# A change to a kernel

A Trainium2 kernel in raw Bass. Each change is traced through the code before it is run; then its result is given, and at the end why.

## The inputs

From the reference program:

~~~python
kernel_name = 'mk_adj_resnorm_d2_adj_r2_86e014'
~~~

The reference program's inputs, by name, type and shape:

~~~text
x: float32 [16, 512, 256]
adj: int32 [16, 512, 512]
L0_gnn_attn_w: float32 [3, 512]
L0_gnn_attn_b: float32 [3]
L0_gnn_W1: float32 [3, 256, 1024]
L0_gnn_b1: float32 [3, 1024]
L0_gnn_W2: float32 [3, 1024, 256]
L0_gnn_b2: float32 [3, 256]
L0_gnn_g1: float32 [3, 256]
L0_gnn_beta1: float32 [3, 256]
L0_gnn_g2: float32 [3, 256]
L0_gnn_beta2: float32 [3, 256]
L1_gnn_W: float32 [256, 256]
L1_gnn_a: float32 [512, 1]
~~~

## The kernel

This version passes the check below.

~~~python
import concourse.bass as bass
from concourse import mybir
from contextlib import ExitStack
B, N, D, F = 16, 512, 256, 1024
FFN_LAYERS = 3
LAST = FFN_LAYERS
LAYERS = FFN_LAYERS + 1
P = 128
NT = N // P
DT = D // P
FT = F // P
EPS = 1e-5
SLOPE = 0.2
MASKED = 9e15
TOP = 16
STREAMS = LAYERS
ORDER = (2, 1, 0, 3)
ROUNDS = B + LAYERS - 1
SLOTS = ROUNDS * LAYERS
BODY = STREAMS * LAYERS
FIRST_STEP = -3
LOOP_FIRST = (LAYERS - 1) * LAYERS + 1
LOOP_COUNT = (SLOTS - LAYERS * (LAYERS - 1) - 3 - LOOP_FIRST) // BODY
def slot(j):
    if not 0 <= j < SLOTS:
        return None
    layer = ORDER[j % LAYERS]
    b = j // LAYERS - layer
    return (layer, b) if 0 <= b < B else None
def is_ffn(j):
    return slot(j) is not None and slot(j)[0] < FFN_LAYERS
def is_last(j):
    return slot(j) is not None and slot(j)[0] == LAST
def is_skip(j):
    return slot(j) is not None and slot(j)[0] == FFN_LAYERS - 1
def is_first(j):
    return slot(j) is not None and slot(j)[0] == 0
def is_any(j):
    return slot(j) is not None
def before(kind, j):
    return sum(1 for m in range(max(0, min(j, SLOTS))) if kind(m))
class Step:
    def __init__(self, k, turn=None):
        self.k, self.turn = k, turn
    def count(self, kind, j, per, extra=0):
        c = per * before(kind, j) + extra
        if self.turn is None:
            return c
        return self.turn * (per * (before(kind, LOOP_FIRST + BODY) - before(kind, LOOP_FIRST))) + c
    def batch(self, j):
        b = slot(j)[1]
        return b if self.turn is None else self.turn * STREAMS + b
def run_steps(engine, step):
    for k in range(FIRST_STEP, LOOP_FIRST):
        step(Step(k))
    with engine.Fori(0, LOOP_COUNT) as turn:
        for k in range(LOOP_FIRST, LOOP_FIRST + BODY):
            step(Step(k, turn))
    for k in range(LOOP_FIRST + LOOP_COUNT * BODY, SLOTS + 1):
        step(Step(k))
def gnn_kernel(nc, x, adj, attn_w, attn_b, W1, b1, W2, b2, g1, beta1, g2, beta2, W, a, out):
    f32, f32r, bf16, i32 = (mybir.dt.float32, mybir.dt.float32r, mybir.dt.bfloat16, mybir.dt.int32)
    ALU = mybir.AluOpType
    ACT = mybir.ActivationFunctionType
    x_v = x.rearrange("b (t p) d -> b p t d", p=P)
    out_v = out.rearrange("b (t p) d -> b p t d", p=P)
    adj_v = adj.rearrange("b (t p) j -> b t p j", p=P)
    ctx = ExitStack()
    with ctx:
        def sb(name, shape, dt=f32):
            return ctx.enter_context(nc.sbuf_tensor(name, shape, dt))
        def bank(name):
            return ctx.enter_context(nc.psum_tensor(name, [P, 512], f32))
        def sem(name):
            return ctx.enter_context(nc.semaphore(name))
        w1h = sb("w1h", [P, FFN_LAYERS, DT, F], f32r)
        w1l = sb("w1l", [P, FFN_LAYERS, DT, F], f32r)
        w2h = sb("w2h", [P, FFN_LAYERS, FT, D], f32r)
        w2l = sb("w2l", [P, FFN_LAYERS, FT, D], f32r)
        wg = sb("wg", [P, DT, D])
        attn_b_w = sb("attn_b_w", [P, FFN_LAYERS, 2, D])
        a_b = sb("a_b", [P, 2, D])
        b2_b = sb("b2_b", [P, FFN_LAYERS, D])
        g1_b = sb("g1_b", [P, FFN_LAYERS, D])
        beta1_b = sb("beta1_b", [P, FFN_LAYERS, D])
        g2_b = sb("g2_b", [P, FFN_LAYERS, D])
        beta2_b = sb("beta2_b", [P, FFN_LAYERS, D])
        attn_bias = sb("attn_bias", [P, FFN_LAYERS])
        b1_col = sb("b1_col", [P, FFN_LAYERS * FT])
        ident = sb("ident", [P, P])
        minus_half = sb("minus_half", [P, NT])
        waited = sb("waited", [P, NT])
        feat = [sb(f"feat{q}", [P, NT, D]) for q in range(STREAMS)]
        mask = [sb(f"mask{q}", [P, NT, N], bf16) for q in range(STREAMS)]
        adj_in = sb("adj_in", [P, N // 2], i32)
        x_again = sb("x_again", [P, NT, D])
        wh = sb("wh", [P, NT, D])
        prob = [sb(f"prob{i}", [P, NT, N]) for i in range(2)]
        small = sb("small", [P, N])
        relu = sb("relu", [P, N])
        hid = [sb(f"hid{i}", [P, NT, D]) for i in range(2)]
        hTh = sb("hTh", [P, DT, N], f32r)
        hTl = sb("hTl", [P, DT, N], f32r)
        gh = sb("gh", [P, 2, N], f32r)
        gl = sb("gl", [P, 2, N], f32r)
        dot = sb("dot", [P, 2, 2, NT])
        source = sb("source", [P, 2, NT])
        carrier = sb("carrier", [P, NT])
        low = sb("low", [P, 2, NT])
        den = sb("den", [P, 2, NT])
        rden = sb("rden", [P, NT])
        top = sb("top", [P, 2, TOP])
        stats = {n: sb(f"stats_{n}", [P, NT, 6]) for n in ("att", "fin", "ffn", "skip")}
        mom = {n: sb(f"mom_{n}", [P, NT, 2]) for n in ("att", "fin", "ffn", "skip")}
        veps = {n: sb(f"veps_{n}", [P, NT]) for n in ("att", "fin", "ffn", "skip")}
        rstd = {n: sb(f"rstd_{n}", [P, NT]) for n in ("att", "fin", "ffn", "skip")}
        tb = [bank(f"tb{i}") for i in range(2)]
        fb = [bank(f"fb{i}") for i in range(2)]
        yb = [bank(f"yb{i}") for i in range(2)]
        ab = [bank(f"ab{i}") for i in range(2)]
        sj = tb[0]
        consts_loaded = sem("consts_loaded")
        ident_ready = sem("ident_ready")
        weights_in = [sem(f"weights_in{i}") for i in range(2)]
        weights_hi = sem("weights_hi")
        weights_lo = sem("weights_lo")
        x_loaded = sem("x_loaded")
        adj_loaded = sem("adj_loaded")
        diag_loaded = sem("diag_loaded")
        again_loaded = sem("again_loaded")
        stored = sem("stored")
        hT_out = sem("hT_out")
        pT_out = sem("pT_out")
        agg_out = sem("agg_out")
        sj_out = sem("sj_out")
        up_out = sem("up_out")
        down_out = sem("down_out")
        xT_out = sem("xT_out")
        wh_out = sem("wh_out")
        hTh_done = sem("hTh_done")
        pT_copied = sem("pT_copied")
        small_done = sem("small_done")
        relu_done = sem("relu_done")
        exp_done = sem("exp_done")
        gelu_done = sem("gelu_done")
        xT_copied = sem("xT_copied")
        wh_copied = sem("wh_copied")
        elu_exp = sem("elu_exp")
        hTl_done = sem("hTl_done")
        gl_done = sem("gl_done")
        dots_done = sem("dots_done")
        masked_done = sem("masked_done")
        cut_done = sem("cut_done")
        elu_in = sem("elu_in")
        ab_read = sem("ab_read")
        att_var = sem("att_var")
        att_norm = sem("att_norm")
        fin_sum = sem("fin_sum")
        fin_var = sem("fin_var")
        fin_norm = sem("fin_norm")
        ffn_sum = sem("ffn_sum")
        ffn_var = sem("ffn_var")
        ffn_norm = sem("ffn_norm")
        skip_sum = sem("skip_sum")
        skip_var = sem("skip_var")
        skip_norm = sem("skip_norm")
        mask_made = sem("mask_made")
        diag_made = sem("diag_made")
        bias_made = sem("bias_made")
        plus_b2 = sem("plus_b2")
        att_rstd = sem("att_rstd")
        fin_rstd = sem("fin_rstd")
        ffn_rstd = sem("ffn_rstd")
        skip_rstd = sem("skip_rstd")
        def stream(j):
            return slot(j)[1] % STREAMS
        chunks = []
        for l in range(FFN_LAYERS):
            for d in range(DT):
                chunks.append((W1[l].rearrange("(d p) n -> p d n", p=P)[:, d, :],
                               w1h[:, l, d, :], w1l[:, l, d, :]))
            for h in range(2):
                rows = slice(h * FT // 2, (h + 1) * FT // 2)
                chunks.append((W2[l].rearrange("(f p) n -> p f n", p=P)[:, rows, :],
                               w2h[:, l, rows, :].rearrange("p f n -> p (f n)"),
                               w2l[:, l, rows, :].rearrange("p f n -> p (f n)")))
        def staged(c):
            return hid[c % 2][:, :, :].rearrange("p t d -> p (t d)")
        def load_views():
            yield wg[:, :, :], W.rearrange("(d p) n -> p d n", p=P)
            yield attn_b_w[:, :, :, :].rearrange("p l s d -> p (l s d)"), attn_w.rearrange("l d -> (l d)")
            yield a_b[:, :, :].rearrange("p s d -> p (s d)"), a.rearrange("d o -> (d o)")
            for dst, src in ((b2_b, b2), (g1_b, g1), (beta1_b, beta1), (g2_b, g2), (beta2_b, beta2)):
                yield dst[:, :, :].rearrange("p l d -> p (l d)"), src.rearrange("l d -> (l d)")
            yield attn_bias[:, :], attn_b
        N_CONSTS = 10
        block = ctx.enter_context(nc.Block())
        @block.sync
        def _(sp):
            for n, (dst, src) in enumerate(load_views()):
                if n:
                    src = src.partition_broadcast(P)
                sp.dma_start(dst, src).then_inc(consts_loaded, 16)
            with nc.allow_non_contiguous_dma(reason="one small load of a bias, turned"):
                sp.dma_start(b1_col[:, :], b1.rearrange("l (f p) -> p (l f)", p=P)).then_inc(consts_loaded, 16)
            for c, (src, hi, lo) in enumerate(chunks):
                if c >= 2:
                    sp.wait_ge(weights_lo, c - 1)
                dst = staged(c)
                if len(src.shape) == 3:
                    dst = dst.rearrange("p (f n) -> p f n", n=D)
                sp.dma_start(dst, src).then_inc(weights_in[c % 2], 16)
            def step(s):
                k = s.k
                if is_skip(k):
                    if before(is_skip, k):
                        sp.wait_ge(skip_sum, s.count(is_skip, k, 1))
                    sp.dma_start(x_again[:, :, :], x_v[s.batch(k)]).then_inc(again_loaded, 16)
                j = k + 3
                if is_first(j):
                    for u in range(2 * NT):
                        if u == 0 and before(is_last, j):
                            sp.wait_ge(diag_made, s.count(is_last, j, NT))
                        elif u or before(is_first, j):
                            sp.wait_ge(mask_made, s.count(is_first, j, 2 * NT, u))
                        cols = slice(u % 2 * (N // 2), (u % 2 + 1) * (N // 2))
                        sp.dma_start(adj_in[:, :], adj_v[s.batch(j), u // 2][:, cols]).then_inc(adj_loaded, 16)
                    if is_last(k):
                        sp.wait_ge(fin_sum, s.count(is_last, k + 1, 1))
                    sp.dma_start(feat[stream(j)][:, :, :], x_v[s.batch(j)]).then_inc(x_loaded, 16)
                if is_last(j):
                    for t in range(NT):
                        if t == 0 and is_first(j - 1):
                            sp.wait_ge(mask_made, s.count(is_first, j, 2 * NT))
                        else:
                            sp.wait_ge(diag_made, s.count(is_last, j, NT, t))
                        sp.dma_start(adj_in[:, 0:P], adj_v[s.batch(j), t][:, t * P:(t + 1) * P])\
                          .then_inc(diag_loaded, 16)
                if is_last(k - 1):
                    sp.wait_ge(fin_norm, s.count(is_last, k, 1))
                    sp.dma_start(out_v[s.batch(k - 1)], hid[(k - 1) % 2][:, :, :]).then_inc(stored, 16)
            run_steps(sp, step)
            sp.wait_ge(stored, 16 * B)
        @block.gpsimd
        def _(pool):
            g = nc.gpsimd
            g.memset(ident[:, :], 0.0).then_inc(ident_ready, 1)
            g.memset(minus_half[:, :], -0.5).then_inc(ident_ready, 1)
            pool.wait_ge(ident_ready, 2)
            g.affine_select(out=ident[:, :], in_=ident[:, :], compare_op=ALU.not_equal, fill=1.0,
                            base=0, pattern=[[-1, P]], channel_multiplier=1).then_inc(ident_ready, 1)
            pool.wait_ge(ident_ready, 3)
            pool.wait_ge(consts_loaded, 16 * N_CONSTS)
            def power(kind):
                return g.tensor_tensor(rstd[kind][:, :], veps[kind][:, :], minus_half[:, :], ALU.pow)
            def may_wait():
                g.tensor_tensor(waited[:, :], minus_half[:, :], minus_half[:, :], ALU.mult)
                pool.drain()
            def make_mask(s, j, u):
                q, t, h = stream(j), u // 2, u % 2
                pool.wait_ge(adj_loaded, s.count(is_first, j, 16 * 2 * NT, 16 * u + 16))
                may_wait()
                half = mask[q][:, t, h * (N // 2):(h + 1) * (N // 2)]
                made = g.tensor_scalar(half, adj_in[:, :], 0.0, -MASKED, ALU.is_le, ALU.mult)
                if t * P // (N // 2) == h:
                    pool.drain()
                    diag = mask[q][:, t, t * P:(t + 1) * P]
                    made = g.affine_select(out=diag, in_=diag, compare_op=ALU.not_equal, fill=0.0, base=0,
                                           pattern=[[-1, P]], channel_multiplier=1)
                made.then_inc(mask_made, 1)
            def make_diagonal(s, j, t):
                pool.wait_ge(diag_loaded, s.count(is_last, j, 16 * NT, 16 * t + 16))
                may_wait()
                g.tensor_scalar(mask[stream(j)][:, t, t * P:(t + 1) * P], adj_in[:, 0:P], 0.0, -MASKED,
                                ALU.is_le, ALU.mult).then_inc(diag_made, 1)
            def masks(s, j, t):
                if is_first(j):
                    make_mask(s, j, 2 * t)
                    make_mask(s, j, 2 * t + 1)
                if is_last(j):
                    make_diagonal(s, j, t)
            def score_bias(s, j, t):
                if t == 0:
                    pool.wait_ge(small_done, s.count(is_any, j + 1, 1))
                    pool.wait_ge(mask_made, s.count(is_first, j + 1, 2 * NT))
                    if before(is_last, j + 1):
                        pool.wait_ge(diag_made, s.count(is_last, j + 1, NT))
                g.tensor_tensor(prob[j % 2][:, t, :], small[:, :], mask[stream(j)][:, t, :], ALU.add)\
                 .then_inc(bias_made, 1)
            def step(s):
                k = s.k
                if is_ffn(k):
                    l = slot(k)[0]
                    pool.wait_ge(hT_out, s.count(is_ffn, k + 1, DT))
                    h = hid[k % 2][:, :, :]
                    bias = b2_b[:, l:l + 1, :].to_broadcast([P, NT, D])
                    g.tensor_tensor(h, h, bias, ALU.add).then_inc(plus_b2, 1)
                masks(s, k + 3, 0)
                masks(s, k + 3, 1)
                if is_skip(k - 1):
                    pool.wait_ge(skip_var, s.count(is_skip, k, 1))
                    power("skip").then_inc(skip_rstd, 1)
                masks(s, k + 3, 2)
                if is_any(k + 2):
                    score_bias(s, k + 2, 0)
                    score_bias(s, k + 2, 1)
                if is_ffn(k + 1):
                    pool.wait_ge(att_var, s.count(is_ffn, k + 2, 1))
                    power("att").then_inc(att_rstd, 1)
                if is_any(k + 2):
                    score_bias(s, k + 2, 2)
                    score_bias(s, k + 2, 3)
                if is_last(k):
                    pool.wait_ge(fin_var, s.count(is_last, k + 1, 1))
                    power("fin").then_inc(fin_rstd, 1)
                if is_ffn(k):
                    pool.wait_ge(ffn_var, s.count(is_ffn, k + 1, 1))
                    power("ffn").then_inc(ffn_rstd, 1)
                masks(s, k + 3, 3)
            run_steps(pool, step)
        @block.scalar
        def _(act):
            ac = nc.scalar
            for c, (src, hi, lo) in enumerate(chunks):
                act.wait_ge(weights_in[c % 2], 16 * (c // 2 + 1))
                ac.activation(hi, staged(c), ACT.Copy).then_inc(weights_hi, 1)
            act.wait_ge(consts_loaded, 16 * N_CONSTS)
            def exponentials(s, j, t):
                act.wait_ge(masked_done, s.count(is_any, j, NT, t + 1))
                p = prob[j % 2][:, t, :]
                ac.activation(p, p, ACT.Exp, bias=low[:, j % 2, t:t + 1], scale=-1.0,
                              accum_out=den[:, j % 2, t:t + 1]).then_inc(exp_done, 1)
            def copy_pT(s, j, t):
                act.wait_ge(pT_out, s.count(is_any, j, NT, t + 1))
                bank = tb[1] if is_last(j) else tb[t % 2]
                ac.activation(prob[j % 2][:, t, :], bank[:, :], ACT.Copy).then_inc(pT_copied, 1)
            def source_scores(s, j, t):
                if t == 0:
                    act.wait_ge(sj_out, s.count(is_any, j + 1, 1))
                    if before(is_any, j):
                        act.wait_ge(bias_made, s.count(is_any, j, NT))
                    ac.activation(small[:, :], sj[:, :], ACT.Copy, scale=SLOPE).then_inc(small_done, 1)
                if before(is_any, j) or t:
                    act.wait_ge(masked_done, s.count(is_any, j, NT, t))
                ac.activation(relu[:, :], sj[:, :], ACT.Relu, bias=source[:, j % 2, t:t + 1], scale=1.0 - SLOPE)\
                  .then_inc(relu_done, 1)
            def step(s):
                k = s.k
                for t in range(NT):
                    if is_any(k + 1):
                        exponentials(s, k + 1, t)
                    if is_ffn(k) and t in (1, 2):
                        d = t - 1
                        act.wait_ge(hT_out, s.count(is_ffn, k, DT, d + 1))
                        ac.activation(hTh[:, d, :], tb[d][:, :], ACT.Copy).then_inc(hTh_done, 1)
                if is_last(k):
                    act.wait_ge(elu_in, s.count(is_last, k + 1, 1))
                    ac.activation(wh[:, :, :], wh[:, :, :], ACT.Exp).then_inc(elu_exp, 1)
                for f in range(FT):
                    if is_ffn(k):
                        l = slot(k)[0]
                        act.wait_ge(up_out, s.count(is_ffn, k, FT, f + 1))
                        if f >= 2:
                            act.wait_ge(down_out, s.count(is_ffn, k, FT, f - 1))
                        b = b1_col[:, l * FT + f:l * FT + f + 1]
                        ac.activation(gh[:, f % 2, :], fb[f % 2][:, :], ACT.Gelu, bias=b)
                        ac.activation(fb[f % 2][:, :], fb[f % 2][:, :], ACT.Gelu, bias=b).then_inc(gelu_done, 1)
                    if is_last(k + 1):
                        if f == 6:
                            copy_pT(s, k + 1, 0)
                        if f >= 4 and is_any(k + 2):
                            source_scores(s, k + 2, f - 4)
                        if f == 7:
                            for t in range(1, NT):
                                copy_pT(s, k + 1, t)
                    else:
                        if is_any(k + 1) and 2 <= f <= 4:
                            if f == 2:
                                copy_pT(s, k + 1, 0)
                            copy_pT(s, k + 1, f - 1)
                        if f >= 4 and is_any(k + 2):
                            source_scores(s, k + 2, f - 4)
                j = k + 3
                if is_last(j):
                    for d in range(DT):
                        act.wait_ge(xT_out, s.count(is_last, j, DT, d + 1))
                        ac.activation(prob[j % 2][:, d, :], tb[d][:, :], ACT.Copy).then_inc(xT_copied, 1)
                    if before(is_last, j):
                        act.wait_ge(fin_sum, s.count(is_last, j, 1))
                    for h in range(2):
                        act.wait_ge(wh_out, s.count(is_last, j, 2, h + 1))
                        rows = wh[:, 2 * h:2 * h + 2, :].rearrange("p t d -> p (t d)")
                        ac.activation(rows, ab[h][:, :], ACT.Copy).then_inc(wh_copied, 1)
            run_steps(act, step)
        @block.vector
        def _(dve):
            v = nc.vector
            for c, (src, hi, lo) in enumerate(chunks):
                dve.wait_ge(weights_hi, c + 1)
                v.tensor_tensor(lo, staged(c), hi.bitcast(f32), ALU.subtract).then_inc(weights_lo, 1)
            dve.wait_ge(consts_loaded, 16 * N_CONSTS)
            def moments(kind, rows, done):
                dve.drain()
                for t in range(NT):
                    v.bn_aggr(mom[kind][:, t, :], stats[kind][:, t, :])
                dve.drain()
                v.tensor_scalar(veps[kind][:, :], mom[kind][:, :, 1], EPS, None, ALU.add).then_inc(done, 1)
            def variance(kind, rows, done):
                dve.drain()
                for t in range(NT):
                    v.bn_stats(stats[kind][:, t, :], rows[:, t, :])
                moments(kind, rows, done)
            def centre(kind, rows, gamma):
                for t in range(NT):
                    v.scalar_tensor_tensor(out=rows[:, t, :], in0=rows[:, t, :], scalar=mom[kind][:, t, 0:1],
                                           in1=gamma, op0=ALU.subtract, op1=ALU.mult)
                dve.drain()
            def scale(kind, rows, dst, beta, done):
                for t in range(NT):
                    last = v.scalar_tensor_tensor(out=dst[:, t, :], in0=rows[:, t, :], scalar=rstd[kind][:, t:t + 1],
                                                  in1=beta, op0=ALU.mult, op1=ALU.add)
                last.then_inc(done, 1)
            def normalise(kind, rows, done):
                for t in range(NT):
                    last = v.tensor_scalar(rows[:, t, :], rows[:, t, :], mom[kind][:, t, 0:1],
                                           rstd[kind][:, t:t + 1], ALU.subtract, ALU.mult)
                last.then_inc(done, 1)
            def cut(s, j, t):
                p, rest = prob[j % 2][:, t, :], ab[1][:, :]
                dve.wait_ge(exp_done, s.count(is_any, j, NT, t + 1))
                v.tensor_copy(carrier[:, t:t + 1], minus_half[:, t:t + 1])
                v.max(top[:, t % 2, 0:8], p)
                dve.drain()
                v.match_replace(rest, top[:, t % 2, 0:8], p, -1.0)
                dve.drain()
                v.max(top[:, t % 2, 8:16], rest)
                dve.drain()
                v.scalar_tensor_tensor(out=p, in0=p, scalar=top[:, t % 2, TOP - 1:TOP], in1=p,
                                       op0=ALU.is_ge, op1=ALU.mult).then_inc(cut_done, 1)
            def masked_scores(s, j, t):
                dve.wait_ge(relu_done, s.count(is_any, j, NT, t + 1))
                dve.wait_ge(bias_made, s.count(is_any, j, NT, t + 1))
                v.tensor_copy(carrier[:, t:t + 1], minus_half[:, t:t + 1])
                p = prob[j % 2][:, t, :]
                v.tensor_tensor_reduce(out=p, in0=p, in1=relu[:, :], scale=-1.0, scalar=3e38, op0=ALU.add,
                                       op1=ALU.min, accum_out=low[:, j % 2, t:t + 1]).then_inc(masked_done, 1)
            def dots(s, j, n):
                l = slot(j)[0]
                if l == LAST:
                    rows, vec = wh, a_b[:, n, :]
                    dve.wait_ge(wh_copied, s.count(is_last, j + 1, 2))
                else:
                    rows, vec = feat[stream(j)], attn_b_w[:, l, n, :]
                    if l == 0:
                        dve.wait_ge(x_loaded, s.count(is_first, j + 1, 16))
                for t in range(NT):
                    v.tensor_tensor_reduce(out=prob[j % 2][:, 2 * n + t // 2, t % 2 * D:(t % 2 + 1) * D],
                                           in0=rows[:, t, :], in1=vec, scale=1.0, scalar=0.0, op0=ALU.mult,
                                           op1=ALU.add, accum_out=dot[:, j % 2, n, t:t + 1])
                if n == 1:
                    dve.drain()
                    bias = 0.0 if l == LAST else attn_bias[:, l:l + 1]
                    v.tensor_scalar(source[:, j % 2, :], dot[:, j % 2, 0, :], bias, 1.0 - SLOPE,
                                    ALU.add, ALU.mult).then_inc(dots_done, 1)
            def attended(s, j, h):
                q, rows = stream(j), hid[j % 2]
                if h == 0:
                    dve.drain()
                    if is_last(j - 2) or is_last(j) and not is_any(j - 2) and before(is_last, j):
                        dve.wait_ge(stored, s.count(is_last, j, 16))
                    dve.wait_ge(exp_done, s.count(is_any, j + 1, NT))
                    v.reciprocal(rden[:, :], den[:, j % 2, :])
                    dve.drain()
                dve.wait_ge(agg_out, s.count(is_any, j, NT, 2 * h + 2))
                for t in (2 * h, 2 * h + 1):
                    got = ab[h][:, (t % 2) * D:(t % 2 + 1) * D]
                    if is_last(j):
                        last = v.tensor_scalar(rows[:, t, :], got, rden[:, t:t + 1], None, ALU.mult)
                    else:
                        last = v.scalar_tensor_tensor(out=rows[:, t, :], in0=got, scalar=rden[:, t:t + 1],
                                                      in1=feat[q][:, t, :], op0=ALU.mult, op1=ALU.add)
                last.then_inc(ab_read, 1)
                if not is_last(j):
                    dve.drain()
                    for t in (2 * h, 2 * h + 1):
                        v.bn_stats(stats["att"][:, t, :], rows[:, t, :])
            def step(s):
                k = s.k
                if is_ffn(k):
                    for d in range(DT):
                        dve.wait_ge(hTh_done, s.count(is_ffn, k, DT, d + 1))
                        v.tensor_tensor(hTl[:, d, :], tb[d][:, :], hTh[:, d, :].bitcast(f32), ALU.subtract)\
                         .then_inc(hTl_done, 1)
                if is_last(k):
                    attended(s, k, 0)
                    attended(s, k, 1)
                    dve.drain()
                    v.tensor_scalar(wh[:, :, :], hid[k % 2][:, :, :], 0.0, None, ALU.min).then_inc(elu_in, 1)
                if is_ffn(k - 1):
                    l, q, h = slot(k - 1)[0], stream(k - 1), hid[(k - 1) % 2]
                    centre("ffn", h, g2_b[:, l, :])
                    dve.wait_ge(ffn_rstd, s.count(is_ffn, k, 1))
                    scale("ffn", h, feat[q], beta2_b[:, l, :], ffn_norm)
                    dve.drain()
                if is_skip(k - 1):
                    dve.wait_ge(again_loaded, s.count(is_skip, k, 16))
                    v.tensor_tensor(feat[q][:, :, :], feat[q][:, :, :], x_again[:, :, :], ALU.add)\
                     .then_inc(skip_sum, 1)
                    variance("skip", feat[q], skip_var)
                if is_last(k - 1):
                    dve.wait_ge(fin_rstd, s.count(is_last, k, 1))
                    normalise("fin", hid[(k - 1) % 2], fin_norm)
                for f in range(FT):
                    if is_ffn(k):
                        dve.wait_ge(gelu_done, s.count(is_ffn, k, FT, f + 1))
                        v.tensor_tensor(gl[:, f % 2, :], fb[f % 2][:, :], gh[:, f % 2, :].bitcast(f32), ALU.subtract)\
                         .then_inc(gl_done, 1)
                    if f < 2 and is_any(k + 2):
                        dots(s, k + 2, f)
                    if f == 2 and is_skip(k - 1):
                        dve.wait_ge(skip_rstd, s.count(is_skip, k, 1))
                        normalise("skip", feat[q], skip_norm)
                    if is_last(k + 1) and 2 <= f < 6:
                        cut(s, k + 1, f - 2)
                    if is_ffn(k + 1):
                        l1, h1 = slot(k + 1)[0], hid[(k + 1) % 2]
                        if f == 3:
                            attended(s, k + 1, 0)
                        if f == 5:
                            attended(s, k + 1, 1)
                            moments("att", h1, att_var)
                        if f == 6:
                            centre("att", h1, g1_b[:, l1, :])
                        if f == 7:
                            dve.wait_ge(att_rstd, s.count(is_ffn, k + 2, 1))
                            scale("att", h1, h1, beta1_b[:, l1, :], att_norm)
                    if f >= 4 and is_any(k + 2):
                        masked_scores(s, k + 2, f - 4)
                if is_last(k):
                    h = hid[k % 2]
                    dve.wait_ge(elu_exp, s.count(is_last, k + 1, 1))
                    v.scalar_tensor_tensor(out=wh[:, :, :], in0=wh[:, :, :], scalar=-1.0,
                                           in1=feat[stream(k)][:, :, :], op0=ALU.add, op1=ALU.add)
                    dve.drain()
                    v.scalar_tensor_tensor(out=h[:, :, :], in0=h[:, :, :], scalar=0.0, in1=wh[:, :, :],
                                           op0=ALU.max, op1=ALU.add).then_inc(fin_sum, 1)
                    variance("fin", h, fin_var)
                if is_ffn(k):
                    h = hid[k % 2]
                    dve.wait_ge(down_out, s.count(is_ffn, k + 1, FT))
                    dve.wait_ge(plus_b2, s.count(is_ffn, k + 1, 1))
                    for i in range(2):
                        rows = h[:, 2 * i:2 * i + 2, :].rearrange("p t d -> p (t d)")
                        last = v.tensor_tensor(rows, yb[i][:, :], rows, ALU.add)
                    last.then_inc(ffn_sum, 1)
                    variance("ffn", h, ffn_var)
            run_steps(dve, step)
        @block.tensor
        def _(pe):
            te = nc.tensor
            pe.wait_ge(ident_ready, 3)
            pe.wait_ge(consts_loaded, 16 * N_CONSTS)
            pe.wait_ge(weights_lo, len(chunks))
            def transpose4(dst, tiles):
                for n, tile in enumerate(tiles):
                    last = te.transpose(dst[:, n * P:(n + 1) * P], tile, ident[:, :])
                return last
            def targets(s, j):
                pe.wait_ge(dots_done, s.count(is_any, j + 1, 1))
                if is_last(j - 1) and is_ffn(j - 2):
                    pe.wait_ge(hTh_done, s.count(is_ffn, j - 2, DT, 1))
                    pe.wait_ge(hTl_done, s.count(is_ffn, j - 2, DT, 1))
                if is_ffn(j - 1):
                    pe.wait_ge(pT_copied, s.count(is_any, j - 1, NT, 3))
                if before(is_any, j):
                    pe.wait_ge(relu_done, s.count(is_any, j, NT))
                if before(is_last, j + 1):
                    pe.wait_ge(xT_copied, s.count(is_last, j + 1, DT))
                transpose4(sj, [dot[:, j % 2, 1, t:t + 1].to_broadcast([P, P]) for t in range(NT)])\
                    .then_inc(sj_out, 1)
            def turn(s, j, t):
                k = j - 1
                if is_last(j):
                    pe.wait_ge(cut_done, s.count(is_last, j, NT, t + 1))
                else:
                    pe.wait_ge(exp_done, s.count(is_any, j, NT, t + 1))
                b = 1 if is_last(j) else t % 2
                if t == b and not is_last(j):
                    if is_ffn(k):
                        pe.wait_ge(hTh_done, s.count(is_ffn, k, DT, b + 1))
                        pe.wait_ge(hTl_done, s.count(is_ffn, k, DT, b + 1))
                    elif before(is_any, j):
                        pe.wait_ge(relu_done, s.count(is_any, j + 1, NT))
                        pe.wait_ge(pT_copied, s.count(is_any, j, NT))
                elif is_last(j):
                    if t:
                        pe.wait_ge(pT_copied, s.count(is_any, j, NT, t))
                    elif is_ffn(k):
                        pe.wait_ge(hTh_done, s.count(is_ffn, k, DT, b + 1))
                        pe.wait_ge(hTl_done, s.count(is_ffn, k, DT, b + 1))
                else:
                    pe.wait_ge(pT_copied, s.count(is_any, j, NT, t - 1))
                if t < 2 and before(is_last, j + 2):
                    pe.wait_ge(xT_copied, s.count(is_last, j + 2, DT))
                transpose4(tb[b], [prob[j % 2][:, t, i * P:(i + 1) * P] for i in range(NT)]).then_inc(pT_out, 1)
            def aggregate(s, j, t):
                x_rows = wh if is_last(j) else feat[stream(j)]
                if t % 2 == 0:
                    if before(is_any, j):
                        pe.wait_ge(ab_read, s.count(is_any, j, 2))
                    if before(is_last, j + 2):
                        pe.wait_ge(wh_copied, s.count(is_last, j + 2, 2))
                pe.wait_ge(pT_copied, s.count(is_any, j, NT, t + 1))
                for i in range(NT):
                    last = te.matmul(ab[t // 2][:, (t % 2) * D:(t % 2 + 1) * D],
                                     prob[j % 2][:, t, i * P:(i + 1) * P], x_rows[:, i, :],
                                     start=(i == 0), stop=(i == NT - 1))
                last.then_inc(agg_out, 1)
            def up(s, k, f):
                l = slot(k)[0]
                if f >= 2:
                    pe.wait_ge(gl_done, s.count(is_ffn, k, FT, f - 1))
                elif before(is_ffn, k):
                    pe.wait_ge(gl_done, s.count(is_ffn, k, FT))
                cols = slice(f * P, (f + 1) * P)
                for n, (w, h) in enumerate([(w1h, hTh), (w1l, hTh), (w1h, hTl)]):
                    for d in range(DT):
                        if f == 0 and n != 1:
                            pe.wait_ge((hTh_done, None, hTl_done)[n], s.count(is_ffn, k, DT, d + 1))
                        last = te.matmul(fb[f % 2][:, :], w[:, l, d, cols], h[:, d, :],
                                         start=(n == 0 and d == 0), stop=(n == 2 and d == DT - 1))
                last.then_inc(up_out, 1)
            def down(s, k, f):
                l = slot(k)[0]
                if f == 0 and before(is_ffn, k):
                    pe.wait_ge(ffn_sum, s.count(is_ffn, k, 1))
                pe.wait_ge(gl_done, s.count(is_ffn, k, FT, f + 1))
                for t in range(NT):
                    rows = yb[t // 2][:, (t % 2) * D:(t % 2 + 1) * D]
                    for n, (g, w) in enumerate([(gh, w2h), (gh, w2l), (gl, w2h)]):
                        last = te.matmul(rows, g[:, f % 2, t * P:(t + 1) * P], w[:, l, f, :],
                                         start=(f == 0 and n == 0 and t % 2 == 0),
                                         stop=(f == FT - 1 and n == 2), skip_group_check=True)
                last.then_inc(down_out, 1)
            def step(s):
                k = s.k
                if is_ffn(k):
                    pe.wait_ge(att_norm, s.count(is_ffn, k + 1, 1))
                    pe.wait_ge(pT_copied, s.count(is_any, k + 1, NT))
                    if before(is_any, k + 2):
                        pe.wait_ge(relu_done, s.count(is_any, k + 2, NT))
                    if before(is_last, k + 3):
                        pe.wait_ge(xT_copied, s.count(is_last, k + 3, DT))
                    for d in range(DT):
                        transpose4(tb[d], [hid[k % 2][:, t, d * P:(d + 1) * P] for t in range(NT)]).then_inc(hT_out, 1)
                    up(s, k, 0)
                    up(s, k, 1)
                for f in range(FT):
                    if is_ffn(k):
                        down(s, k, f)
                        if f + 2 < FT:
                            up(s, k, f + 2)
                    if is_last(k + 1):
                        if f == 2 and is_any(k + 2):
                            targets(s, k + 2)
                        if f >= 4:
                            turn(s, k + 1, f - 4)
                        if f >= 5:
                            aggregate(s, k + 1, f - 5)
                        if f == 7:
                            aggregate(s, k + 1, 3)
                    else:
                        if is_any(k + 1):
                            if f == 0:
                                turn(s, k + 1, 0)
                                turn(s, k + 1, 1)
                            if f in (1, 2):
                                turn(s, k + 1, f + 1)
                            if 1 <= f <= 4:
                                aggregate(s, k + 1, f - 1)
                        if f == 2 and is_any(k + 2):
                            targets(s, k + 2)
                j = k + 3
                if is_last(j):
                    q = stream(j)
                    pe.wait_ge(skip_norm, s.count(is_skip, k, 1))
                    pe.wait_ge(pT_copied, s.count(is_any, k + 2, NT))
                    pe.wait_ge(relu_done, s.count(is_any, k + 3, NT))
                    pe.wait_ge(ab_read, s.count(is_any, k + 2, 2))
                    for d in range(DT):
                        transpose4(tb[d], [feat[q][:, t, d * P:(d + 1) * P] for t in range(NT)]).then_inc(xT_out, 1)
                    for d in range(DT):
                        pe.wait_ge(xT_copied, s.count(is_last, j, DT, d + 1))
                    for t in range(NT):
                        for d in range(DT):
                            last = te.matmul(ab[t // 2][:, (t % 2) * D:(t % 2 + 1) * D],
                                             prob[j % 2][:, d, t * P:(t + 1) * P], wg[:, d, :],
                                             start=(d == 0), stop=(d == DT - 1))
                        if t % 2:
                            last.then_inc(wh_out, 1)
            run_steps(pe, step)
_INS = ["x", "adj", "L0_gnn_attn_w", "L0_gnn_attn_b", "L0_gnn_W1", "L0_gnn_b1", "L0_gnn_W2", "L0_gnn_b2",
        "L0_gnn_g1", "L0_gnn_beta1", "L0_gnn_g2", "L0_gnn_beta2", "L1_gnn_W", "L1_gnn_a"]
_OUT = (B, N, D)
def kernel(**inputs):
    import numpy as np
    import concourse.bacc as bacc
    from concourse import mybir as mb
    from concourse.bass_utils import run_bass_kernel_spmd
    nc = bacc.Bacc("TRN2", target_bir_lowering=False, num_devices=1)
    arrays, args = {}, []
    for name in _INS:
        v = np.ascontiguousarray(inputs[name])
        arrays[f"in_{name}"] = v
        args.append(nc.dram_tensor(f"in_{name}", v.shape, mb.dt.from_np(v.dtype), kind="ExternalInput").ap())
    args.append(nc.dram_tensor("out_0", _OUT, mb.dt.float32, kind="ExternalOutput").ap())
    gnn_kernel(nc, *args)
    r = run_bass_kernel_spmd(nc, [arrays], core_ids=[0])
    return r.results[0]["out_0"]
~~~

## The check

Each version is built for the chip and then run in the instruction-level simulator with its race detector on. The run must end, and the outputs must be finite and agree with the reference within bounds. A version can fail by a data race, a semaphore race, a deadlock, NaN or inf, wrong values, a read of memory that it has not written, or a refusal by the build. The simulator fills memory that was never written with NaN and refuses most reads of bytes that still belong to an earlier tile. The race detector takes semaphore waits and drains, with what follows from them, as order. Queue order serves between TensorE's matmuls and transposes, except in the row-tile case below; on another engine it does not order a compute instruction's write after an earlier compute instruction's read, whatever the distance. It also counts as data races, when nothing orders them, two engines on one PSUM bank and 32-partition quadrant, reads included; two matmuls from different row tiles of one tiling mode into one bank and quadrant; and two Pool instructions in which different Q7 cores both read or both write the same 16 partitions, the cores being counted from each operand's start partition. A wait on an engine's compute instruction covers its earlier compute instructions. Most reads of SBUF or PSUM bytes last written under another tensor's name are refused, padding included.

## Change 1, to the kernel above

~~~diff
--- before.py
+++ after.py
@@ -64,7 +64,7 @@
     ACT = mybir.ActivationFunctionType
     x_v = x.rearrange("b (t p) d -> b p t d", p=P)
     out_v = out.rearrange("b (t p) d -> b p t d", p=P)
-    adj_v = adj.rearrange("b (t p) j -> b t p j", p=P)
+    adj_v = adj.rearrange("b (t p) j -> b p t j", p=P)
     ctx = ExitStack()
     with ctx:
         def sb(name, shape, dt=f32):
@@ -92,7 +92,6 @@
         waited = sb("waited", [P, NT])
         feat = [sb(f"feat{q}", [P, NT, D]) for q in range(STREAMS)]
         mask = [sb(f"mask{q}", [P, NT, N], bf16) for q in range(STREAMS)]
-        adj_in = sb("adj_in", [P, N // 2], i32)
         x_again = sb("x_again", [P, NT, D])
         wh = sb("wh", [P, NT, D])
         prob = [sb(f"prob{i}", [P, NT, N]) for i in range(2)]
@@ -218,24 +217,11 @@
                     sp.dma_start(x_again[:, :, :], x_v[s.batch(k)]).then_inc(again_loaded, 16)
                 j = k + 3
                 if is_first(j):
-                    for u in range(2 * NT):
-                        if u == 0 and before(is_last, j):
-                            sp.wait_ge(diag_made, s.count(is_last, j, NT))
-                        elif u or before(is_first, j):
-                            sp.wait_ge(mask_made, s.count(is_first, j, 2 * NT, u))
-                        cols = slice(u % 2 * (N // 2), (u % 2 + 1) * (N // 2))
-                        sp.dma_start(adj_in[:, :], adj_v[s.batch(j), u // 2][:, cols]).then_inc(adj_loaded, 16)
                     if is_last(k):
                         sp.wait_ge(fin_sum, s.count(is_last, k + 1, 1))
+                    elif before(is_first, j):
+                        sp.wait_ge(dots_done, s.count(is_any, j - 3, 1))
                     sp.dma_start(feat[stream(j)][:, :, :], x_v[s.batch(j)]).then_inc(x_loaded, 16)
-                if is_last(j):
-                    for t in range(NT):
-                        if t == 0 and is_first(j - 1):
-                            sp.wait_ge(mask_made, s.count(is_first, j, 2 * NT))
-                        else:
-                            sp.wait_ge(diag_made, s.count(is_last, j, NT, t))
-                        sp.dma_start(adj_in[:, 0:P], adj_v[s.batch(j), t][:, t * P:(t + 1) * P])\
-                          .then_inc(diag_loaded, 16)
                 if is_last(k - 1):
                     sp.wait_ge(fin_norm, s.count(is_last, k, 1))
                     sp.dma_start(out_v[s.batch(k - 1)], hid[(k - 1) % 2][:, :, :]).then_inc(stored, 16)
@@ -256,39 +242,47 @@
             def may_wait():
                 g.tensor_tensor(waited[:, :], minus_half[:, :], minus_half[:, :], ALU.mult)
                 pool.drain()
-            def make_mask(s, j, u):
-                q, t, h = stream(j), u // 2, u % 2
-                pool.wait_ge(adj_loaded, s.count(is_first, j, 16 * 2 * NT, 16 * u + 16))
-                may_wait()
-                half = mask[q][:, t, h * (N // 2):(h + 1) * (N // 2)]
-                made = g.tensor_scalar(half, adj_in[:, :], 0.0, -MASKED, ALU.is_le, ALU.mult)
-                if t * P // (N // 2) == h:
-                    pool.drain()
-                    diag = mask[q][:, t, t * P:(t + 1) * P]
-                    made = g.affine_select(out=diag, in_=diag, compare_op=ALU.not_equal, fill=0.0, base=0,
-                                           pattern=[[-1, P]], channel_multiplier=1)
-                made.then_inc(mask_made, 1)
-            def make_diagonal(s, j, t):
-                pool.wait_ge(diag_loaded, s.count(is_last, j, 16 * NT, 16 * t + 16))
-                may_wait()
-                g.tensor_scalar(mask[stream(j)][:, t, t * P:(t + 1) * P], adj_in[:, 0:P], 0.0, -MASKED,
-                                ALU.is_le, ALU.mult).then_inc(diag_made, 1)
+            def load_adjacency(s, j):
+                if is_first(j):
+                    if before(is_any, j - 2):
+                        pool.wait_ge(bias_made, s.count(is_any, j - 2, NT))
+                        may_wait()
+                    g.dma_start(mask[stream(j)][:, :, :], adj_v[s.batch(j)]).then_inc(adj_loaded, 16)
+                if is_last(j):
+                    pool.wait_ge(bias_made, s.count(is_any, j - 6, NT))
+                    may_wait()
+                    for t in range(NT):
+                        cols = slice(t * P, (t + 1) * P)
+                        g.dma_start(mask[stream(j)][:, t, cols], adj_v[s.batch(j)][:, t, cols])\
+                         .then_inc(diag_loaded, 16)
             def masks(s, j, t):
                 if is_first(j):
-                    make_mask(s, j, 2 * t)
-                    make_mask(s, j, 2 * t + 1)
+                    if t == 0:
+                        pool.wait_ge(adj_loaded, s.count(is_first, j + 1, 16))
+                        may_wait()
+                    tile = mask[stream(j)][:, t, :]
+                    g.tensor_scalar(tile, tile, 0.0, -MASKED, ALU.is_le, ALU.mult)
+                    pool.drain()
+                    diag = mask[stream(j)][:, t, t * P:(t + 1) * P]
+                    g.affine_select(out=diag, in_=diag, compare_op=ALU.not_equal, fill=0.0, base=0,
+                                    pattern=[[-1, P]], channel_multiplier=1).then_inc(mask_made, 1)
                 if is_last(j):
-                    make_diagonal(s, j, t)
+                    if t == 0:
+                        pool.wait_ge(diag_loaded, s.count(is_last, j + 1, 16 * NT))
+                        may_wait()
+                    diag = mask[stream(j)][:, t, t * P:(t + 1) * P]
+                    g.tensor_scalar(diag, diag, 0.0, -MASKED, ALU.is_le, ALU.mult).then_inc(diag_made, 1)
             def score_bias(s, j, t):
                 if t == 0:
                     pool.wait_ge(small_done, s.count(is_any, j + 1, 1))
-                    pool.wait_ge(mask_made, s.count(is_first, j + 1, 2 * NT))
+                    pool.wait_ge(mask_made, s.count(is_first, j + 1, NT))
                     if before(is_last, j + 1):
                         pool.wait_ge(diag_made, s.count(is_last, j + 1, NT))
                 g.tensor_tensor(prob[j % 2][:, t, :], small[:, :], mask[stream(j)][:, t, :], ALU.add)\
                  .then_inc(bias_made, 1)
             def step(s):
                 k = s.k
+                load_adjacency(s, k + 4)
                 if is_ffn(k):
                     l = slot(k)[0]
                     pool.wait_ge(hT_out, s.count(is_ffn, k + 1, DT))
~~~

### Trace

1. The diff, hunk by hunk.
 - `adj_v` becomes "b p t j": indexing a batch gives [128, 4, 512].
 - `adj_in` (1 KiB per partition, i32) goes.
 - SP loses both adjacency load blocks, with their waits on `mask_made` and `diag_made`. The `feat` load gains `elif before(is_first, j): sp.wait_ge(dots_done, ...)`.
 - Pool loses `make_mask` and `make_diagonal`, and gains `load_adjacency`: DMAs from DRAM int32 straight into bf16 `mask[q]`, incrementing `adj_loaded` by 16 per batch and `diag_loaded` by 4 × 16.
 - `masks` now works in place, with 4 `mask_made` increments per batch where there were 8. `score_bias` waits on NT instead of 2*NT.
 - Pool's `step` opens with `load_adjacency(s, k + 4)`.

2. Slot table. `ORDER` = (2,1,0,3) puts batch b at slots 4b+2 (layer 0), 4b+5, 4b+8 and 4b+15 (last). `SLOTS` = 76, `LOOP_FIRST` = 13, `BODY` = 16 and `LOOP_COUNT` = 48 // 16 = 3, so the loop covers k = 13..60 and the tail 61..76. The first load, j = 2, comes at k = -2, which the prologue (from -3) reaches. Its masks are made at k = -1 and read by `score_bias` at k = 0.

3. Are the new DMA operands legal? `mask[stream(j)][:, :, :]` is [128,4,512] bf16 and `adj_v[batch]` is [128,4,512] int32. The Trainium skill's DMA page ties casting to SWDGE, issued from GpSimd, which is what `g.dma_start` uses. The partition is dim 0 and the last dim is contiguous on both sides. The full load has 512 runs, the diagonal loads 128 each. Diagonal shapes agree: [128,128] on both sides. A cast of an integer to bf16 keeps its sign and zero, so `is_le 0.0` gives the same truth. Legal.

4. Does the view pick the right elements? Old row tile t was `adj_v[b, t]`, rows t*128+p. New `[b][:, t, :]` names the same rows. The diagonal `cols` are t*128..(t+1)*128, as before. The full load fills all 2048 columns of the partition, so every byte is written under the name `mask` before `tensor_scalar` reads it.

5. Can the layer 0 load overwrite a mask still being read? Only `score_bias` reads `mask` outside `masks`. For j = 18 (batch 4, stream 0) the previous user is batch 0, whose last slot is 15. `score_bias` of 15 is issued at k = 13; the load is at k = 14, after `pool.wait_ge(bias_made, s.count(is_any, j - 2, NT))`, which counts slots through 15. `bias_made` is attached to the reading instructions, so the wait is completion, and Pool's earlier mask writes fall under it. j = 2 has no earlier user. j = 6 waits for 4 (slot 2 only), already issued at k = 0 while the load is at k = 2. Closed by that wait line.

6. And the diagonal reload? For j = 15, k = 11, stream 0, the last reader is layer 2 of batch 0 at slot 8 = j - 7. `count(is_any, j - 6, NT)` covers slots through 8: 2, 5, 6, 8, so 16. It was issued at k = 6, so the wait cannot block for ever. The next reader is `score_bias` of 15, at k = 13; the masks run at k = 12. The four destinations are disjoint, and nothing else writes the neighbouring bytes between k = 11 and k = 12, so small-write handling cannot lose anything.

7. Can the wait on a Pool-made semaphore deadlock? The greatest slot required by a first load is j - 3 = k + 1. `score_bias(s, k + 2, ...)` in step k - 1 is slot k + 1, all four rows. Those instructions precede the wait in Pool's own queue. `adj_loaded` and `diag_loaded` are awaited one step after issue. No cycle through Pool.

8. Could a partial DMA count pass a wait? `adj_loaded` for j is awaited at k = j - 3 with `count(is_first, j + 1, 16)`; the next load is at step k = j on the same queue after that wait, so one is in flight. `diag_loaded` has four in flight, but the wait asks for all 64 per batch, and the next group starts at step j, after it. The skill warns that shared semaphores mislead at intermediate thresholds; here only the complete total is tested.

9. Loop arithmetic. In the body j = k + 4 runs 17..32: firsts 18, 22, 26, 30; lasts 19, 23, 27, 31. Slots 13..28 are all occupied, so a turn adds 16 × 4 = 64 to `bias_made`; j - 6 is at least 13, so the period holds. Per turn `adj_loaded` adds 64, `diag_loaded` 256, `mask_made` 16. Turn 2, j = 30: batch 8 + 7 = 15, which is real slot 62. Turn 2, j = 31: batch 8 + 4 = 12, real slot 63. The tail loads j = 67, 71, 75 as batches 13, 14, 15. No batch missed or out of bounds.

10. In-place mask work. `tensor_scalar(tile, tile, ...)`, then `pool.drain()`, then `affine_select` on the diagonal with `mask_made`. The next t touches other bytes. All operands start at partition 0, so each Q7 core keeps its own partitions. `may_wait` writes `waited` and drains each time, so its repeated writes are ordered. `score_bias` waits for `mask_made` with NT: for j = 2 that is 4, exactly the four increments from k = -1. For j = 15, `diag_made` must be 4, from k = 12. Both are issued before. No other engine waits on either semaphore any more.

11. What did SP's removed waits order besides `adj_in`? The `feat` load at j reuses the stream of batch b - 4, whose last slot is j - 3 = k. For j = 18, k = 15 is last, and `sp.wait_ge(fin_sum, ...)` remains. DVE's `fin_sum` follows a drain after its final read of `feat`; the PE transposes of `feat` precede through `xT_out`, `wh_out`, `wh_copied` and the dots. Bytes closed.

12. Could two x loads now overlap on `x_loaded`? Without the mask waits, j = 2, 6, 10, 14 would be free to run together. The new `elif` waits `dots_done` at `before(is_any, j - 3)`: 1 for j = 6 (slot 2), 3 for j = 10 (2, 5, 6), 6 for j = 14. Each includes slot j - 4, whose dots follow DVE's `x_loaded` wait. DVE runs those dots at step j - 6, needing only the previous x load, so there is no cycle. From j = 18 on, `fin_sum` of slot k comes after the dots of k - 1. Closed.

13. Other SP work: `x_again` keeps its `skip_sum` wait, the store its `fin_norm` wait, and DVE its `stored` wait in `attended`. None passed through the mask semaphores. `prob` writes by `score_bias` still follow `small_done`, hence `sj_out` and `dots_done`.

14. Weighing. Nothing found is left open. The riskiest new access is the casting DMA into `mask[stream(j)]` while the old batch's last slot may be reading; `bias_made` through slot j - 3 closes it, and the `dots_done` wait closes the x semaphore. What remains is modest doubt about a dynamically addressed casting DMA in the loop, where the skill supports the cast. The forecast is a pass.

Verdict before the run: it passes the check (chance of passing: 87 in 100).

### Result

The version passed the check.

## Why change 1 passed

A near version failed with a semaphore race:

~~~text
SemaphoreRace: DVE (I-3345) waits for semaphore $106 x_loaded >= 16, which can be met by SP (I-84) (incremented it to 16) and also by SP (I-88) (incremented it to 64): on hardware the wait may pass after either.
~~~

From that version to this one:

~~~diff
--- before.py
+++ after.py
@@ -220,4 +220,6 @@
                     if is_last(k):
                         sp.wait_ge(fin_sum, s.count(is_last, k + 1, 1))
+                    elif before(is_first, j):
+                        sp.wait_ge(dots_done, s.count(is_any, j - 3, 1))
                     sp.dma_start(feat[stream(j)][:, :, :], x_v[s.batch(j)]).then_inc(x_loaded, 16)
                 if is_last(k - 1):
~~~

The weakest place is the shared semaphore `x_loaded`. The change removes SP's `adj_in` loads and their waits, and those waits also spaced the `feat` loads. Before, load j = 6 followed waits on `mask_made`. Pool reached batch 1's masks only after `score_bias` of slot 2, which waits `small_done`, and so `sj_out` and `dots_done`.

Without them, `is_last(k)` is false for j = 2, 6, 10 and 14 (k = -1, 3, 7, 11), so in the near version nothing spaces the four loads. The message shows it: DVE's wait for `x_loaded >= 16` can be met by I-84 (to 16) and by I-88 (to 64), likely the loads of j = 2 and j = 14, since four loads make 64.

The added `elif before(is_first, j): sp.wait_ge(dots_done, s.count(is_any, j - 3, 1))` asks for 1, 3 and 6 dots. Each count includes slot j - 4, whose dots follow DVE's wait for the previous x load. From j = 18 the `fin_sum` wait does this.

The rule is the message's. The Trainium skill's DMA page gives the hardware reason: two DMAs in flight on one semaphore can fill each other's count. The new mask DMAs are held by `bias_made` and by waits for complete totals.

The trace in hindsight. The forecast was right. Step 12 decided it: it asked whether x loads could overlap on `x_loaded` and closed that with the `dots_done` wait, counts 1, 3 and 6, which recount correctly. The slot table, the `bias_made` counts 4 and 16, the per-turn sums 64, 64, 256 and 16, and the tail batches 13, 14 and 15 also recount. The pass settles, for build and simulator, the doubt in step 14 about the casting DMA in the loop; a run on a chip is not run.

To carry over. When removing DMA loads and their waits from a queue, check whether those waits also kept a later load on the same queue, with one shared semaphore, from being issued with no order after either the previous one's completion or its consumer's wait for it.
